# A change to a kernel

A Trainium2 kernel in raw Bass. Each change is traced through the code before it is run; then its result is given, and at the end why.

## The inputs

From the reference program:

~~~python
kernel_name = 'mk_cond_seq_d2_seqx_r4_d72e26'
~~~

The reference program's inputs, by name, type and shape:

~~~text
x: float32 [32, 256, 256]
cond_2048: float32 [32, 512]
mask_BxS_ff1: float32 [32, 256]
mask_BxS_ik0: int32 [32, 256]
L0_cond_norm_w: float32 [256]
L0_cond_norm_b: float32 [256]
L0_cond_q_w: float32 [256, 256]
L0_cond_q_b: float32 [256]
L0_cond_k_w: float32 [256, 256]
L0_cond_k_b: float32 [256]
L0_cond_v_w: float32 [256, 256]
L0_cond_v_b: float32 [256]
L0_cond_emb_w: float32 [512, 512]
L0_cond_emb_b: float32 [512]
L0_cond_sb_norm_w: float32 [256]
L0_cond_sb_norm_b: float32 [256]
L0_cond_out_w: float32 [256, 256]
L0_cond_out_b: float32 [256]
L1_cond_norm_scale: float32 [256]
L1_cond_norm_bias: float32 [256]
L1_cond_Wq: float32 [256, 256]
L1_cond_bq: float32 [256]
L1_cond_Wk: float32 [256, 256]
L1_cond_bk: float32 [256]
L1_cond_Wv: float32 [256, 256]
L1_cond_bv: float32 [256]
L1_cond_film_emb_W: float32 [512, 512]
L1_cond_film_emb_b: float32 [512]
L1_cond_film_norm_scale: float32 [256]
L1_cond_film_norm_bias: float32 [256]
L1_cond_film_out_W: float32 [256, 256]
L1_cond_film_out_b: float32 [256]
~~~

## The kernel

This version passes the check below. Parts that the changes do not touch are left out, as marked.

~~~python
from contextlib import ExitStack
import numpy as np
import concourse.bass as bass
from concourse import mybir
F32 = mybir.dt.float32
F32R = mybir.dt.float32r
I32 = mybir.dt.int32
ALU = mybir.AluOpType
ACT = mybir.ActivationFunctionType
AX = mybir.AxisListType
B = 32
T = 256
D = 256
H = 16
DH = 16
E = 512
EPS = 1e-5
# ... lines 18 to 30 stand in the diff
    return 16 * copies * (n // ring + 1)
# ... lines 32 to 37 stand in the diff
    yd = nc.dram_tensor("y_normed", (B, 128, 2, D), F32, kind="Internal").ap()
    with ExitStack() as ctx:
        def sb(name, shape, dt=F32, scope=ctx):
            return scope.enter_context(nc.sbuf_tensor("sb_" + name, shape, dt))
        def sem(name):
            return ctx.enter_context(nc.semaphore(name))
# ... lines 44 to 49 stand in the diff
        Wol = [sb(f"Wol{l}", [128, 2, D]) for l in range(2)]
        W0h, W0l = sb("W0h", [128, 3, 2, D]), sb("W0l", [128, 3, 2, D])
        W1h, W1l = sb("W1h", [128, 3, 2, D]), sb("W1l", [128, 3, 2, D])
        with ExitStack() as first:
            heads_of = [[sb(f"{c}s{i}", [128, 8, T], scope=first) for c in "QK"] for i in range(RING)]
            Qs, Ks = ([pair[w] for pair in heads_of] for w in range(2))
        later = [sb(f"v{i}", [128, 2, T]) for i in range(8 * RING)]
        Vp = [sb(f"Vp{i}", [128, 2, H, 17]) for i in range(RING)]
        ident = sb("ident", [128, 128])
        xt = [sb(f"xt{i}", [128, 2, D]) for i in range(2)]
        xn = sb("xn", [128, 2, D])
        xT = sb("xT", [128, 2, T])
        xT2 = sb("xT2", [128, 2, T])
        qp = [sb(f"qp{i}", [128, 2, 2, T]) for i in range(2)]
        yT = [sb(f"yT{i}", [128, 4, T]) for i in range(2)]
        yr = sb("yr", [128, 2, D])
        Yn = [sb(f"Yn{i}", [128, 2, D]) for i in range(2)]
        rb = sb("rb", [128, 5, D])
# ... lines 68 to 70 left out
        cm = [sb(f"cm{i}", [128, 2 * H]) for i in range(2)]
# ... lines 72 to 74 left out
        mv = sb("mv", [128, 4, 2])
        ve = sb("ve", [128, 4])
        rs = sb("rs", [128, 4])
# ... lines 78 to 82 left out
        bq = sb("bq", [128, 8])
        col = sb("col", [128, 2, 18])
        cT = sb("cT", [128, 4, B])
        FA = sb("FA", [128, 2, 2, B])
        FB = sb("FB", [128, 2, 2, B])
# ... lines 88 to 99 left out
        with ExitStack() as first:
            P = [sb(f"P{i}", [128, 1024], scope=first) for i in range(4)]
        last = [sb(f"w{i}", [128, 2, T]) for i in range(8)]
        with ExitStack() as first:
# ... lines 104 to 106 left out
            cond_sb = sb("cond", [B, 2 * D], scope=first)
# ... lines 108 to 110 left out
            ev = sb("ev", [128, 2, 4, B], scope=first)
            es = sb("es", [128, 2, 2 * D], scope=first)
            sum4 = sb("sum4", [128, B], scope=first)
# ... lines 114 to 121 left out
        y0 = [unit() for _ in range(3)]
# ... lines 123 to 134 left out
        R = [psT[0][:, 0:512], psT[0][:, 512:1024], psT[1][:, 0:512], psT[1][:, 512:1024],
             psM[0][:, :], psM[1][:, :], psY[:, :], psX[:, :]]
# ... lines 137 to 143 stand in the diff
        s_x = [sem(f"s_x{i}") for i in range(2)]
        s_st, s_rs, s_xn, s_xtr, s_xT, s_xl = (sem(f"s_{n}") for n in ("st", "rs", "xn", "xtr", "xT", "xl"))
        s_w0, s_w1 = sem("s_w0"), sem("s_w1")
        s_lw = [sem(f"s_lw{i}") for i in range(3)]
        s_qm, s_qf, s_hi, s_lo = (sem(f"s_{n}") for n in ("qm", "qf", "hi", "lo"))
        s_in = [[sem(f"s_{c}in{i}") for i in range(RING)] for c in "qk"]
        s_vm, s_vb, s_v = sem("s_vm"), sem("s_vb"), sem("s_v")
        s_sm, s_mx, s_cx, s_ct, s_cs = (sem(f"s_{n}") for n in ("sm", "mx", "cx", "ct", "cs"))
        s_cin = [sem(f"s_cin{i}") for i in range(2)]
        s_sT, s_ex, s_pv, s_ye, s_yt, s_yd, s_yr, s_y = (
            sem(f"s_{n}") for n in ("sT", "ex", "pv", "ye", "yt", "yd", "yr", "y"))
        s_yo = [sem(f"s_yo{i}") for i in range(2)]
# ... lines 156 to 162 stand in the diff
        e_kr = [sem(f"e_kr{i}") for i in range(2)]
        e_out = sem("e_out")
        (e_f0, e_f1, e_o0, e_o1, e_tr, e_k, e_q, e_v, e_kt, e_qt, e_kv, e_y) = (
            sem(f"e_{n}") for n in ("f0", "f1", "o0", "o1", "tr", "k", "q", "v", "kt", "qt", "kv", "y"))
        (e_u0, e_u1, e_t0, e_t1, e_xn, e_xT, e_ke, e_kn, e_vk, e_qe, e_yn) = (
            sem(f"e_{n}") for n in ("u0", "u1", "t0", "t1", "xn", "xT", "ke", "kn", "vk", "qe", "yn"))
        (e_h0, e_h1, e_x1, e_st0, e_st1, e_xl, e_dq, e_mk, e_mq, e_bd, e_ken, e_yd, e_ob) = (
            sem(f"e_{n}") for n in ("h0", "h1", "x1", "st0", "st1", "xl", "dq", "mk", "mq", "bd", "ken", "yd",
                                    "ob"))
        e_xb, e_xo, e_rs0, e_rs1, e_qs = (sem(f"e_{n}") for n in ("xb", "xo", "rs0", "rs1", "qs"))
        e_hh0, e_hh1, e_hl0, e_hl1, e_kd, e_kb, s_wo = (
            sem(n) for n in ("e_hh0", "e_hh1", "e_hl0", "e_hl1", "e_kd", "e_kb", "s_wo"))
# ... lines 175 to 184 left out
        def _(sp):
# ... lines 186 to 249 left out
            def second(t):
                freed(sp, t)
                if ok(t + 2):
                    load(t + 2)
                    yload(t + 2)
                if ok(t - 1):
                    n = t - 1
                    if n >= 2:
                        sp.wait_ge(e_mk, n - 1)
                    sp.dma_start(kr[n % 2][:, 0, :], nd[n:n + 1, :].to_broadcast([128, T])).then_inc(e_kr[n % 2], 16)
                if ok(t - 6):
                    n = t - 6
                    sp.wait_ge(e_ob, n + 1)
                    sp.dma_start(out[n].rearrange("(k p) d -> p k d", p=128), ob).then_inc(e_out, 16)
            for t in range(TURNS):
# ... lines 265 to 277 left out
                if t + 1 < RING:
# ... lines 279 to 282 left out
                    sp.wait_ge(s_md, 32)
                if t == B:
# ... lines 285 to 294 stand in the diff
        def _(g):
            g.memset(ph[:, :], -0.5).then_inc(p_pool, 1)
            g.wait_ge(p_pool, 1)
            g.memset(zero[:, :], 0.0).then_inc(p_pool, 1)
            def xnorm(n):
                g.wait_ge(s_st, 4 * n + 4)
                if n >= 1:
                    g.wait_ge(s_xn, n)
                k = slice(0, 2)
                g.tensor_scalar(ve[:, k], mv[:, k, 1], EPS, None, ALU.add).then_inc(s_rs, 1)
                g.wait_ge(s_rs, 3 * n + 1)
                g.tensor_tensor(rs[:, k], ve[:, k], ph[:, :], ALU.pow).then_inc(s_rs, 1)
# ... lines 307 to 316 left out
            def ynorm(n):
# ... lines 318 to 332 left out
            def split(n, w):
                g.wait_ge(s_qf, 2 * n + w + 1)
                g.tensor_scalar(qp[w][:, 0, :, :].bitcast(F32R), qp[w][:, 1, :, :], 1.0, 0.0, ALU.mult, ALU.add)\
                    .then_inc(s_hi, 1)
                g.wait_ge(s_hi, 2 * n + w + 1)
                g.tensor_tensor(qp[w][:, 1, :, :].bitcast(F32R), qp[w][:, 1, :, :], qp[w][:, 0, :, :], ALU.subtract)\
                    .then_inc(s_lo, 1)
            def csplit(n):
                g.wait_ge(s_mx, 8 * n + 8)
                if n >= 1:
                    g.wait_ge(s_ct, n)
                c = cm[n % 2][:, :].rearrange("p (j o k) -> p o j k", j=8, o=2)
                hi, lo = (cx[:, :, z, :].rearrange("p o (j k) -> p o j k", j=8) for z in range(2))
                g.tensor_scalar(hi.bitcast(F32R), c, 1.0, 0.0, ALU.mult, ALU.add).then_inc(s_cx, 1)
                g.wait_ge(s_cx, 2 * n + 1)
                g.tensor_tensor(lo.bitcast(F32R), c, hi, ALU.subtract).then_inc(s_cx, 1)
            def vmask(n):
                if n == 0:
                    g.wait_ge(p_act, 1)
                g.wait_ge(s_vb, n + 1)
                if n >= RING:
                    g.wait_ge(s_pv, 4 * (n - RING) + 4)
                for k in range(2):
                    ins = g.tensor_scalar(Vp[n % RING][:, k, :, 0:16], vb[:, k, :].rearrange("p (h d) -> p h d", d=DH),
                                          mT[:, k, n:n + 1], 1.0, ALU.mult, ALU.mult)
                ins.then_inc(s_v, 1)
# ... lines 359 to 410 left out
            def second(t):
# ... lines 412 to 423 left out
                    qs_(t - 2)
                    ken_(t - 2)
# ... lines 426 to 449 stand in the diff
            a.wait_ge(s_ld[0], 16 * LOADS[0])
            a.activation(ones[:, :, :].bitcast(F32R), fr[:, :, :], ACT.Identity)
            a.wait_ge(p_pe, 1)
            for k, dst in enumerate((mT, kT)):
                ins = a.activation(dst[:, :, :], psX[:, 2 * B * k:2 * B * k + 2 * B].rearrange("p (k b) -> p k b", k=2),
                                   ACT.Identity)
            ins.then_inc(p_act, 1)
            a.wait_ge(p_act, 1)
            def exps(t, i):
                n, g = stage(t, i, LAG_S)
                if ok(n):
                    G = 8 * n + g
# ... lines 462 to 468 stand in the diff
                    a.wait_ge(s_vm, n)
                a.activation(xT[:, :, :].bitcast(F32R), psX[:, :].rearrange("p (k t) -> p k t", k=2),
                             ACT.Identity).then_inc(s_xT, 1)
            def qk(n, w):
                a.wait_ge(s_qm, 2 * n + w + 1)
                if n >= 1:
                    a.wait_ge(s_in[w][(n - 1) % RING], landed(n - 1, RING, (4, 5)[w]))
                for o in range(2):
                    ins = a.activation(qp[w][:, 1, o, :], home("qk"[w], n)[:, T * o:T * o + T], ACT.Identity,
                                       bias=bq[:, 2 * w + o:2 * w + o + 1])
                ins.then_inc(s_qf, 1)
            def cturned(n):
                a.wait_ge(s_ct, n + 1)
# ... lines 482 to 492 stand in the diff
                    a.wait_ge(p_film, 22)
                if n >= 2:
                    a.wait_ge(e_h[l], n - 1)
                for d in range(2):
                    ins = a.activation(ub[l][n % 2][:, d, :], src[:, d, :], ACT.Identity,
                                       bias=FB[:, l, d, n:n + 1], scale=FA[:, l, d, n:n + 1])
                ins.then_inc(e_u[l], 1)
            def t_(n, l):
# ... lines 501 to 503 left out
                a.activation(th[l][n % 2], ub[l][n % 2], ACT.Tanh).then_inc(e_t[l], 1)
# ... lines 505 to 559 left out
            def second(t):
# ... lines 561 to 582 left out
                    xT_(t - 1)
                if ok(t - 5):
# ... lines 585 to 640 stand in the diff
            def stats(n, k):
                if k == 0:
                    v.wait_ge(s_x[n % 2], landed(n, 2))
                    if n >= 1:
                        v.wait_ge(s_xn, n)
# ... lines 646 to 651 stand in the diff
            v.tensor_scalar(mr3[:, :], irow[:, :], 1, None, ALU.is_equal).then_inc(p_mneg, 1)
            v.wait_ge(p_mneg, 1)
            v.tensor_scalar(keep[:, :], mr3[:, :], -1.0, 1.0, ALU.mult, ALU.add).then_inc(p_mneg, 1)
            v.wait_ge(p_mneg, 2)
            v.tensor_scalar(mr3[:, :], mr3[:, :], NEG, None, ALU.mult).then_inc(p_mneg, 1)
            v.tensor_scalar(mr2[:, :], mrow[:, :], -1.0, 1.0, ALU.mult, ALU.add).then_inc(p_ve, 1)
            v.wait_ge(p_ve, 1)
            v.tensor_scalar(mr2[:, :], mr2[:, :], -1000000.0, None, ALU.mult).then_inc(p_ve, 1)
            v.wait_ge(p_ve, 2)
            v.tensor_copy(mp[:, 0, :].bitcast(F32R), mr2[:, :]).then_inc(p_ve, 1)
            v.wait_ge(p_ve, 3)
            v.tensor_tensor(mp[:, 1, :].bitcast(F32R), mr2[:, :], mp[:, 0, :], ALU.subtract).then_inc(p_ve, 1)
            def first_weight(n):
                v.wait_ge(s_lw[n], 16)
                for k in range(2):
                    ins = v.tensor_scalar(W0h[:, n, k, :].bitcast(F32R), W[0][n][:, k, :], col[:, 0, k:k + 1], None,
                                          ALU.mult)
                ins.then_inc(s_w0, 1)
                v.wait_ge(s_w0, 2 * n + 1)
                for k in range(2):
                    ins = v.scalar_tensor_tensor(W0l[:, n, k, :].bitcast(F32R), W[0][n][:, k, :], col[:, 0, k:k + 1],
                                                 W0h[:, n, k, :], ALU.mult, ALU.subtract)
                ins.then_inc(s_w0, 1)
# ... lines 675 to 707 left out
            def out_weight(l, m):
                if m == 0:
                    v.tensor_copy(Woh[l][:, :, :].bitcast(F32R), Wo[l][:, :, :]).then_inc(s_wo, 1)
                else:
                    v.wait_ge(s_wo, 3 * l + 1)
                    v.tensor_tensor(Wol[l][:, m - 1, :].bitcast(F32R), Wo[l][:, m - 1, :], Woh[l][:, m - 1, :],
                                    ALU.subtract).then_inc(s_wo, 1)
            def for_later(m):
                if m < 10:
                    film(m)
                elif m < 22:
                    second_weight((m - 10) // 4, (m - 10) // 2 % 2, m % 2)
                elif m < 28:
                    out_weight((m - 22) // 3, (m - 22) % 3)
            def reduce(n, j):
# ... lines 723 to 730 stand in the diff
                    v.wait_ge(s_vm, n)
                v.tensor_tensor(xT2[:, :, :].bitcast(F32R), psX[:, :].rearrange("p (k t) -> p k t", k=2),
                                xT[:, :, :], ALU.subtract).then_inc(s_xl, 1)
            def vbias(n):
                v.wait_ge(s_vm, n + 1)
                if n == 0:
                    v.wait_ge(p_vb, 1)
                else:
                    v.wait_ge(s_v, n)
                v.tensor_tensor(vb[:, :, :], home("v", n).rearrange("p (k d) -> p k d", k=2),
                                rb[:, 0:1, :].to_broadcast([128, 2, D]), ALU.add).then_inc(s_vb, 1)
            def divide(n, k):
                v.wait_ge(s_yt, 2 * n + k + 1)
                if n >= 1:
                    v.wait_ge(s_y, n)
                ps = psY[:, :].rearrange("p (h d) -> p h d", d=32)
                v.reciprocal(rd[:, :], ps[:, :, 16]).then_inc(s_yd, 1)
                v.wait_ge(s_yd, 8 * n + 4 * k + 1)
                v.tensor_tensor(yr[:, k, :].rearrange("p (h d) -> p h d", d=DH), ps[:, :, 0:16],
                                rd[:, :].rearrange("p (h a) -> p h a", a=1).to_broadcast([128, H, DH]),
                                ALU.mult).then_inc(s_yd, 1)
            def ystats(n, k):
                v.wait_ge(s_yd, 8 * n + 4 * k + 2)
                v.bn_stats(st[:, 2 + k, :], yr[:, k, :]).then_inc(s_yd, 1)
                v.wait_ge(s_yd, 8 * n + 4 * k + 3)
                v.bn_aggr(mv[:, 2 + k, :], st[:, 2 + k, :]).then_inc(s_yd, 1)
# ... lines 757 to 844 left out
            def mq_(n):
# ... lines 846 to 848 left out
                v.tensor_reduce(qm[:, :], tq[n % 2].rearrange("p k (h d) -> p (k h) d", d=DH), AX.X, ALU.max,
                                negate=True).then_inc(e_mq, 1)
            def second(t):
# ... lines 852 to 873 left out
                if ok(t - 1):
# ... lines 875 to 932 stand in the diff
            def product(dst, lhs, rhs, o=None, r=None):
# ... lines 934 to 949 left out
            def column(dst, l, w):
                for o in range(2):
                    for k in range(2):
                        ins = pe.matmul(dst[:, o:o + 1], W[l][w][:, k, 128 * o:128 * o + 128],
                                        col[:, l, 2 + k:3 + k], start=(k == 0), stop=(k == 1))
                return ins
            def row(dst, l, w):
                for k in range(2):
                    ins = pe.matmul(dst, col[:, l, 2 + k:3 + k].to_broadcast([128, 128]), W[l][w][:, k, :],
                                    start=(k == 0), stop=(k == 1))
                return ins
            def embed(l):
                for k in range(4):
                    ins = pe.matmul(psT[0][32 * k:32 * k + 32, 512 * l:512 * l + 512], cT[:, k, :], EW[:, l, k, :],
                                    start=True, stop=True)
                return ins
# ... lines 966 to 972 stand in the diff
            pe.wait_ge(p_mneg, 2)
            for n, src in enumerate((mrow, keep)):
                for k in range(2):
                    c = 2 * B * n + B * k
# ... lines 977 to 1006 stand in the diff
                pe.wait_ge(s_ex, 8 * n + 2 * gr + 2)
# ... lines 1008 to 1040 stand in the diff
                ins.then_inc(s_yt, 1)
            def xturn(n):
                pe.wait_ge(s_xn, n + 1)
                if n == 2:
                    pe.wait_ge(s_qf, 4)
                elif n >= 3:
                    pe.wait_ge(s_vb, n)
                for d in range(2):
                    for k in range(2):
                        ins = pe.transpose(psX[:, 256 * d + 128 * k:256 * d + 128 * k + 128],
                                           xn[:, k, 128 * d:128 * d + 128], ident[:, :])
                ins.then_inc(s_xtr, 1)
            def qk(n, w):
                if w == 0:
# ... lines 1055 to 1073 stand in the diff
                elif n >= 1:
                    pe.wait_ge(e_u0, n)
                turned(r_f0, [y0[n % 3][:, i, :] for i in range(2)]).then_inc(e_f0, 1)
            def o0_(n):
# ... lines 1078 to 1082 left out
                elif n >= 1:
# ... lines 1084 to 1171 left out
            def second(t):
# ... lines 1173 to 1190 left out
                    y_(t - 3)
                if ok(t - 4):
# ... lines 1193 to 1279 stand in the diff
def by_d(arrays):
    return [np.moveaxis(np.asarray(a).reshape(*a.shape[:-1], 4, 2, 2, DH), (-3, -2, -1, -4), (-4, -3, -2, -1))
            .reshape(a.shape) for a in arrays]
def packed(inputs):
# ... lines 1284 to 1286 left out
    c = [layer(inputs, 0, "norm_w norm_b") + by_d(layer(inputs, 0, "q_b k_b"))
         + layer(inputs, 0, "emb_b sb_norm_w sb_norm_b v_b"),
         layer(inputs, 1, "norm_scale norm_bias bq bk film_emb_b film_norm_scale film_norm_bias bv")]
# ... lines 1290 to 1319 left out
~~~

## The check

Each version is built for the chip and then run in the instruction-level simulator with its race detector on. The run must end, and the outputs must be finite and agree with the reference within bounds. A version can fail by a data race, a semaphore race, a deadlock, NaN or inf, wrong values, a read of memory that it has not written, or a refusal by the build. The simulator fills memory that was never written with NaN and refuses most reads of bytes that still belong to an earlier tile.

## Change 1, to the kernel above

~~~diff
--- before.py
+++ after.py
@@ -18,13 +18,13 @@
 NEG = -1.0e30
 RING = 4
 LAG_M = 13
-LAG_S = 26
+LAG_S = 28
+UNITS = "R0 R1 S0 S1 R2 S2 S3 R3 R4 S4 R5 S5 R6 R7 S6 S7".split()
 LOADS = (4, 2, 1, 5)
-AFTER_LONG = (3, 5, 7)
 SHIFTS, MASKS = slice(3, 128, 32), slice(7, 128, 32)
 TURNS = B + 5
 ROUNDS = B + 6
-EARLY = {(B + 1, 6): 0, (B + 2, 4): 1}
+EARLY = 2
 def ok(n):
     return 0 <= n < B
 def landed(n, ring, copies=1):
@@ -32,6 +32,23 @@
 def stage(t, i, lag):
     s = 8 * t + i - lag
     return s // 8, s % 8
+def places():
+    place, had, count, b = {}, {}, {"R": 0, "S": 0}, 0
+    for t in range(TURNS):
+        for kind, i in UNITS:
+            n, j = stage(t, int(i), LAG_M if kind == "R" else LAG_S)
+            if not ok(n):
+                continue
+            count[kind] += 1
+            if count["S"] == 0:
+                b = 1 if count["R"] % 2 else 2
+            elif kind == "S" and count["R"] == 8 * B:
+                b = 0 if b == 1 else 1
+            else:
+                b = (b + 1) % 3
+            place[kind, n, j] = b, had.get(b)
+            had[b] = kind, n, j
+    return place, had
 def kernel_body(nc, x, cond, mask_f, mask_i, weights, emb, cols, rows, ident_d, diag_d, fill, out):
     md = nc.dram_tensor("mask_parts", (B, 2, T), F32, kind="Internal").ap()
     nd = nc.dram_tensor("key_mask", (B, T), F32, kind="Internal").ap()
@@ -44,6 +61,8 @@
         psT = [ctx.enter_context(nc.psum_tensor(f"psT{i}", [128, 1024], F32)) for i in range(2)]
         psMM = ctx.enter_context(nc.psum_tensor("psM", [128, 1024], F32))
         psM = [psMM[:, 512 * i:512 * i + 512] for i in range(2)]
+        pairs = [psT[0], psT[1], psMM]
+        place, at_last = places()
         psY = ctx.enter_context(nc.psum_tensor("psY", [128, 512], F32))
         psX = ctx.enter_context(nc.psum_tensor("psX", [128, 512], F32))
         Woh = [sb(f"Woh{l}", [128, 2, D]) for l in range(2)]
@@ -137,7 +156,7 @@
         r_v, r_q, r_kt, r_f0, r_f1, r_k, r_tr = (
             R[b].rearrange("p (k t) -> p k t", k=2) for b in (0, 2, 3, 4, 5, 6, 7))
         r_qt, r_o0, r_kv, r_o1 = r_q, r_f1, r_k, r_f0
-        apart = {("q", 0): R[0], ("k", 0): R[1], ("v", 0): R[2], ("q", 1): R[3], ("v", 1): R[1]}
+        apart = {("q", 0): R[0], ("k", 0): R[1], ("v", 0): R[2], ("q", 1): R[0], ("v", 1): R[1]}
         def home(what, n):
             return apart.get((what, n), psX[:, :])
         s_ld = [sem(f"s_ld{i}") for i in range(4)]
@@ -156,7 +175,7 @@
         p_ve, p_pe, p_act, p_pool, p_mneg, p_film = (
             sem(f"p_{n}") for n in ("ve", "pe", "act", "pool", "mneg", "film"))
         p_fill, p_vb, s_cond = sem("p_fill"), sem("p_vb"), sem("s_cond")
-        p_sum = sem("p_sum")
+        p_sum, p_zero = sem("p_sum"), sem("p_zero")
         s_md = sem("s_md")
         e_y0 = [sem(f"e_y0{i}") for i in range(3)]
         e_xr = [sem(f"e_xr{i}") for i in range(3)]
@@ -285,10 +304,10 @@
                     for n in range(2):
                         load(n)
                         yload(n)
-                for i in range(8):
-                    if (t, i) in EARLY:
-                        second(EARLY[t, i])
-            for t in range(len(EARLY), ROUNDS):
+                if t == B + 2:
+                    second(0)
+                    second(1)
+            for t in range(EARLY, ROUNDS):
                 second(t)
             sp.wait_ge(e_out, 16 * B)
         @block.gpsimd
@@ -426,24 +445,22 @@
                 if ok(t - 5):
                     hl_(t - 5)
             for t in range(TURNS):
-                for i in range(8):
-                    if (t, i) in EARLY:
-                        second(EARLY[t, i])
-                    if i == 2 and ok(t - 5):
-                        ynorm(t - 5)
-                    if i == 4 and ok(t):
-                        split(t, 0)
-                    if i == 5 and ok(t - 2):
-                        csplit(t - 2)
-                    if i == 6 and ok(t):
-                        split(t, 1)
-                    if (t, i) == (0, 2):
-                        xnorm(1)
-                    if i == 7 and t >= 1 and ok(t + 1):
-                        xnorm(t + 1)
-                    if i == 7 and ok(t):
-                        vmask(t)
-            for t in range(len(EARLY), ROUNDS):
+                if ok(t - 5):
+                    ynorm(t - 5)
+                if t == B + 2:
+                    second(0)
+                if ok(t - 2):
+                    csplit(t - 2)
+                if t == B + 2:
+                    second(1)
+                if ok(t - 1):
+                    vmask(t - 1)
+                if ok(t + 1):
+                    xnorm(t + 1)
+                if ok(t):
+                    split(t, 0)
+                    split(t, 1)
+            for t in range(EARLY, ROUNDS):
                 second(t)
         @block.scalar
         def _(a):
@@ -462,7 +479,7 @@
                     a.wait_ge(s_sT, G + 1)
                     if G >= 4:
                         a.wait_ge(s_pv, (G - 4) // 2 + 1)
-                    a.activation(P[G % 4][:, :], psT[G % 2][:, :], ACT.Exp).then_inc(s_ex, 1)
+                    a.activation(P[G % 4][:, :], pairs[place["S", n, g][0]][:, :], ACT.Exp).then_inc(s_ex, 1)
             def xturned(n):
                 a.wait_ge(s_xtr, n + 1)
                 if n >= 1:
@@ -482,11 +499,12 @@
                 if n >= 1:
                     a.wait_ge(s_cin[(n - 1) % 2], landed(n - 1, 2))
                 a.activation(ct[:, :].bitcast(F32R), psY[0:64, 0:128], ACT.Identity).then_inc(s_cs, 1)
-            def yturn(n, gr):
-                a.wait_ge(s_pv, 4 * n + gr + 1)
+            def yturn(n, half):
+                a.wait_ge(s_pv, 4 * n + 2 * half + 2)
                 if n >= 2:
                     a.wait_ge(s_yt, 2 * n - 2)
-                a.activation(yT[n % 2][:, gr, :], psY[:, 0:T], ACT.Identity).then_inc(s_ye, 1)
+                a.activation(yT[n % 2][:, 2 * half:2 * half + 2, :], psY[:, :].rearrange("p (g t) -> p g t", g=2),
+                             ACT.Identity).then_inc(s_ye, 1)
             def u_(n, l, src):
                 a.wait_ge(e_f[l], n + 1)
                 if n == 0:
@@ -585,56 +603,65 @@
                     hh_(t - 5, 1)
                 if ok(t - 4):
                     u_(t - 4, 1, r_f1)
-            def slot(t, i):
-                if (t, i) in ((0, 2), (0, 4)):
-                    a.wait_ge(p_pe, 1 + i // 2)
-                    a.wait_ge(s_ld[1], 16 * LOADS[1])
-                    for c in range(i - 2, i):
-                        ins = a.activation(bq[:, c:c + 1], psM[i // 2 - 1][:, c % 2:c % 2 + 1], ACT.Identity,
-                                           bias=col[:, 0, 4 + c:5 + c])
-                    ins.then_inc(p_act, 1)
-                    a.wait_ge(p_act, 1 + i // 2)
-                if (t, i) == (1, 4):
+            def biases(w):
+                a.wait_ge(p_pe, 2 + w)
+                a.wait_ge(s_ld[1], 16 * LOADS[1])
+                for c in range(2 * w, 2 * w + 2):
+                    ins = a.activation(bq[:, c:c + 1], psM[w][:, c % 2:c % 2 + 1], ACT.Identity, bias=col[:, 0, 4 + c:5 + c])
+                ins.then_inc(p_act, 1)
+                a.wait_ge(p_act, 2 + w)
+            def embedded(l):
+                a.wait_ge(p_pe, 6 + l)
+                a.activation(es[:, l, :], psT[0][:, 512 * l:512 * l + 512], ACT.Identity).then_inc(p_act, 1)
+            def gathered():
+                a.wait_ge(p_pe, 8)
+                a.activation(ev[:, :, :, :], psT[0][:, 0:8 * B].rearrange("p (l o b) -> p l o b", l=2, o=4), ACT.Identity)
+                for o in range(2):
+                    a.activation(bq[:, 4 + o:5 + o], psT[0][:, 256 + o:257 + o], ACT.Identity,
+                                 bias=col[:, 1, 6 + o:7 + o])
+                    ins = a.activation(bq[:, 6 + o:7 + o], psT[0][:, 258 + o:259 + o], ACT.Identity,
+                                       bias=col[:, 1, 16 + o:17 + o])
+                ins.then_inc(p_act, 1)
+            for t in range(TURNS):
+                if ok(t):
+                    xturned(t)
+                if t == 0:
+                    biases(0)
+                if t == 2:
+                    embedded(1)
+                if t == B + 2:
+                    second(0)
+                exps(t, 0)
+                if ok(t - 4):
+                    yturn(t - 4, 0)
+                exps(t, 1)
+                exps(t, 2)
+                if t == B + 2:
+                    second(1)
+                exps(t, 3)
+                if ok(t):
+                    qk(t, 0)
+                if t == 1:
                     a.wait_ge(p_pe, 5)
-                    a.activation(tc[:, :, :], psM[1][:, 0:4 * B].rearrange("p (k b) -> p k b", k=4), ACT.Tanh,
+                    a.activation(tc[:, :, :], psY[:, 0:4 * B].rearrange("p (k b) -> p k b", k=4), ACT.Tanh,
                                  scale=0.5).then_inc(p_act, 1)
-                if (t, i) in ((1, 7), (2, 1)):
-                    l = 1 - i // 7
-                    a.wait_ge(p_pe, 6 + l)
-                    a.activation(es[:, l, :], psT[0][:, 512 * l:512 * l + 512], ACT.Identity).then_inc(p_act, 1)
-                if (t, i) == (2, 6):
-                    a.wait_ge(p_pe, 8)
-                    a.activation(ev[:, :, :, :], psT[1][:, 0:8 * B].rearrange("p (l o b) -> p l o b", l=2, o=4),
-                                 ACT.Identity)
-                    for o in range(2):
-                        a.activation(bq[:, 4 + o:5 + o], psT[1][:, 512 + o:513 + o], ACT.Identity,
-                                     bias=col[:, 1, 6 + o:7 + o])
-                        ins = a.activation(bq[:, 6 + o:7 + o], psT[1][:, 514 + o:515 + o], ACT.Identity,
-                                           bias=col[:, 1, 16 + o:17 + o])
-                    ins.then_inc(p_act, 1)
-                if i == 0 and ok(t - 4):
+                exps(t, 4)
+                if ok(t - 4):
                     yturn(t - 4, 1)
-                if i == 1 and ok(t):
-                    xturned(t)
-                if i == 2 and ok(t - 4):
-                    yturn(t - 4, 2)
-                if i == 3 and ok(t):
-                    qk(t, 0)
-                if i == 4 and ok(t - 4):
-                    yturn(t - 4, 3)
-                if i == 5 and ok(t):
+                if ok(t - 2):
+                    cturned(t - 2)
+                if t == 0:
+                    biases(1)
+                exps(t, 5)
+                if ok(t):
                     qk(t, 1)
-                if i == 6 and ok(t - 3):
-                    yturn(t - 3, 0)
-                if i == 7 and ok(t - 2):
-                    cturned(t - 2)
-                exps(t, i)
-            for t in range(TURNS):
-                for i in range(8):
-                    if (t, i) in EARLY:
-                        second(EARLY[t, i])
-                    slot(t, i)
-            for t in range(len(EARLY), ROUNDS):
+                exps(t, 6)
+                exps(t, 7)
+                if t == 1:
+                    embedded(0)
+                if t == 2:
+                    gathered()
+            for t in range(EARLY, ROUNDS):
                 second(t)
         @block.vector
         def _(v):
@@ -646,6 +673,7 @@
                 v.bn_stats(st[:, k, :], xt[n % 2][:, k, :]).then_inc(s_st, 1)
                 v.wait_ge(s_st, 4 * n + 2 * k + 1)
                 v.bn_aggr(mv[:, k, :], st[:, k, :]).then_inc(s_st, 1)
+            v.memset(psY[:, T:2 * T], 0.0).then_inc(p_zero, 1)
             stats(0, 0)
             stats(0, 1)
             v.wait_ge(s_ld[0], 16 * LOADS[0])
@@ -723,8 +751,8 @@
                 v.wait_ge(s_sm, 8 * n + j + 1)
                 if n >= 2 and j == 0:
                     v.wait_ge(s_cx, 2 * n - 2)
-                v.tensor_reduce(cm[n % 2][:, 4 * j:4 * j + 4], psMM[:, :].rearrange("p (k t) -> p k t", k=4),
-                                AX.X, ALU.max, negate=True).then_inc(s_mx, 1)
+                scores = pairs[place["R", n, j][0]][:, :].rearrange("p (k t) -> p k t", k=4)
+                v.tensor_reduce(cm[n % 2][:, 4 * j:4 * j + 4], scores, AX.X, ALU.max, negate=True).then_inc(s_mx, 1)
             def xlow(n):
                 v.wait_ge(s_xT, n + 1)
                 if n >= 1:
@@ -875,58 +903,70 @@
                     xl_(t - 1)
                 if ok(t - 3):
                     yd_(t - 3)
-            def slot(t, i):
-                if (t, i) == (0, 2):
-                    v.wait_ge(p_pe, 4)
-                    v.tensor_tensor(rb[:, 0, :], rb[:, 0, :], psY[:, 0:256], ALU.add).then_inc(p_vb, 1)
-                if (t, i) == (1, 4):
-                    v.tensor_reduce(sum4[:, :], ident[:, :].rearrange("p (j b) -> p b j", j=4), AX.X, ALU.add)\
-                        .then_inc(p_sum, 1)
-                    v.wait_ge(p_act, 4)
-                    v.scalar_tensor_tensor(cT[:, :, :], tc[:, :, :], 1.0,
-                                           psM[1][:, 0:4 * B].rearrange("p (k b) -> p k b", k=4),
-                                           ALU.add, ALU.mult).then_inc(p_film, 1)
-                    v.wait_ge(p_film, 1)
-                    v.tensor_scalar(cT[:, :, :], cT[:, :, :], 0.5, None, ALU.mult).then_inc(p_film, 1)
-                if (t, i) == (3, 0):
-                    v.wait_ge(p_pe, 9)
-                    v.tensor_tensor(rb[:, 2, :], rb[:, 2, :], psT[0][:, 0:256], ALU.add).then_inc(p_ve, 1)
+            def maxima(t, i):
                 n, j = stage(t, i, LAG_M)
                 if ok(n):
                     reduce(n, j)
-                if i == 0 and ok(t - 5):
-                    divide(t - 5, 1)
-                if i == 1 and ok(t):
+            def first_turn():
+                first_weight(1)
+                stats(1, 0)
+                stats(1, 1)
+                v.wait_ge(s_rs, 6)
+                v.wait_ge(s_xtr, 1)
+                for k in range(2):
+                    ins = v.tensor_scalar(xn[:, k, :], xt[1][:, k, :], mv[:, k, 0:1], rs[:, k:k + 1],
+                                          ALU.subtract, ALU.mult)
+                ins.then_inc(s_xn, 1)
+                first_weight(2)
+                v.wait_ge(p_pe, 4)
+                v.tensor_tensor(rb[:, 0, :], rb[:, 0, :], psY[:, 0:256], ALU.add).then_inc(p_vb, 1)
+            def swish():
+                v.tensor_reduce(sum4[:, :], ident[:, :].rearrange("p (j b) -> p b j", j=4), AX.X, ALU.add)\
+                    .then_inc(p_sum, 1)
+                v.wait_ge(p_act, 4)
+                v.scalar_tensor_tensor(cT[:, :, :], tc[:, :, :], 1.0, psY[:, 0:4 * B].rearrange("p (k b) -> p k b", k=4),
+                                       ALU.add, ALU.mult).then_inc(p_film, 1)
+                v.wait_ge(p_film, 1)
+                v.tensor_scalar(cT[:, :, :], cT[:, :, :], 0.5, None, ALU.mult).then_inc(p_film, 1)
+            for t in range(TURNS):
+                if t == 3:
+                    v.wait_ge(p_pe, 9)
+                    v.tensor_tensor(rb[:, 2, :], rb[:, 2, :], psT[0][:, 512:768], ALU.add).then_inc(p_ve, 1)
+                maxima(t, 0)
+                maxima(t, 1)
+                if ok(t):
                     xlow(t)
-                if (t, i) == (0, 1):
-                    first_weight(1)
-                    stats(1, 0)
-                    stats(1, 1)
-                    v.wait_ge(s_rs, 6)
-                    v.wait_ge(s_xtr, 1)
-                    for k in range(2):
-                        ins = v.tensor_scalar(xn[:, k, :], xt[1][:, k, :], mv[:, k, 0:1], rs[:, k:k + 1],
-                                              ALU.subtract, ALU.mult)
-                    ins.then_inc(s_xn, 1)
-                    first_weight(2)
-                if i == 2 and ok(t - 5):
+                if t == 0:
+                    first_turn()
+                maxima(t, 2)
+                if t >= 1 and ok(t + 1):
+                    stats(t + 1, 0)
+                if ok(t - 5):
                     ystats(t - 5, 1)
-                if i == 7 and ok(t):
+                if t == 1:
+                    swish()
+                maxima(t, 3)
+                if t >= 4:
+                    for_later(t - 4)
+                maxima(t, 4)
+                if t >= 1 and ok(t + 1):
+                    stats(t + 1, 1)
+                if t == B + 2:
+                    second(0)
+                maxima(t, 5)
+                if t == B + 2:
+                    second(1)
+                maxima(t, 6)
+                if ok(t - 4):
+                    divide(t - 4, 0)
+                maxima(t, 7)
+                if ok(t - 4):
+                    ystats(t - 4, 0)
+                if ok(t):
                     vbias(t)
-                if i in (3, 5) and t >= 1 and ok(t + 1):
-                    stats(t + 1, i // 2 - 1)
-                if i == 4 and ok(t - 4):
-                    divide(t - 4, 0)
-                if i == 6 and ok(t - 4):
-                    ystats(t - 4, 0)
-                if i in (2, 4, 6) and t >= 5:
-                    for_later(3 * (t - 5) + i // 2 - 1)
-            for t in range(TURNS):
-                for i in range(8):
-                    if (t, i) in EARLY:
-                        second(EARLY[t, i])
-                    slot(t, i)
-            for t in range(len(EARLY), ROUNDS):
+                if ok(t - 4):
+                    divide(t - 4, 1)
+            for t in range(EARLY, ROUNDS):
                 second(t)
         @block.tensor
         def _(pe):
@@ -966,7 +1006,7 @@
             def gather(l):
                 for o in range(4):
                     c = 4 * B * l + B * o
-                    ins = pe.matmul(psT[1][:, c:c + B], es[:, l, 128 * o:128 * o + 128], sum4[:, :], start=True,
+                    ins = pe.matmul(psT[0][:, c:c + B], es[:, l, 128 * o:128 * o + 128], sum4[:, :], start=True,
                                     stop=True)
                 return ins
             pe.wait_ge(s_ld[0], 16 * LOADS[0])
@@ -977,30 +1017,44 @@
                     ins = pe.transpose(psX[:, c:c + B], src[:, 128 * k:128 * k + 128], ident[0:B, 0:B])
             ins.then_inc(p_pe, 1)
             pe.wait_ge(p_act, 1)
-            def scores(n, g):
-                G = 8 * n + g
+            def freed_pair(kind, n, j):
+                b, before = place[kind, n, j]
+                if before:
+                    k, m, i = before
+                    pe.wait_ge(s_mx if k == "R" else s_ex, 8 * m + i + 1)
+                return pairs[b]
+            def scores(t, i):
+                n, g = stage(t, i, LAG_S)
+                if not ok(n):
+                    return
                 if g == 0:
                     pe.wait_ge(s_cin[n % 2], landed(n, 2))
-                if G >= 2:
-                    pe.wait_ge(s_ex, G - 1)
+                if 8 * n + g == 0:
+                    pe.wait_ge(p_act, 7)
+                    pe.wait_ge(p_ve, 5)
+                    pe.wait_ge(p_pool, 3)
+                pair = freed_pair("S", n, g)
                 for m in range(2):
                     for o in range(2):
                         p, c = 64 * o, 512 * o + 256 * m
-                        ins = pe.matmul(psT[G % 2][:, c:c + 256],
+                        ins = pe.matmul(pair[:, c:c + 256],
                                         Ks[n % RING][p:p + 64, g, 128 * m:128 * m + 128].bitcast(F32R),
                                         Qs[n % RING][p:p + 64, g, :].bitcast(F32R), start=True, stop=True)
                 ins.then_inc(s_sT, 1)
-            def rowmax(n, j):
+            def rowmax(t, i):
+                n, j = stage(t, i, LAG_M)
+                if not ok(n):
+                    return
                 if j == 0:
                     pe.wait_ge(s_in[0][n % RING], landed(n, RING, 4))
                     pe.wait_ge(s_in[1][n % RING], landed(n, RING, 5))
-                if 8 * n + j >= 1:
-                    pe.wait_ge(s_mx, 8 * n + j)
+                if 8 * n + j == 0:
+                    pe.wait_ge(s_vb, 1)
+                pair = freed_pair("R", n, j)
                 for k in range(2):
                     for o in range(2):
-                        p = 64 * o
-                        ins = pe.matmul(psM[o][:, 256 * k:256 * k + 256],
-                                        Qs[n % RING][p:p + 64, j, 128 * k:128 * k + 128].bitcast(F32R),
+                        p, c = 64 * o, 512 * o + 256 * k
+                        ins = pe.matmul(pair[:, c:c + 256], Qs[n % RING][p:p + 64, j, 128 * k:128 * k + 128].bitcast(F32R),
                                         Ks[n % RING][p:p + 64, j, :].bitcast(F32R), start=True, stop=True)
                 ins.then_inc(s_sm, 1)
             def values(n, gr):
@@ -1008,33 +1062,33 @@
                 if gr == 0:
                     pe.wait_ge(s_v, n + 1)
                     if n >= 1:
-                        pe.wait_ge(s_yd, 8 * n - 6)
-                if gr == 1 and ok(n + 1):
-                    pe.wait_ge(s_cs, n + 2)
-                elif gr == 2 and n >= 1:
-                    pe.wait_ge(s_yd, 8 * n - 2)
-                elif gr >= 1:
-                    pe.wait_ge(s_ye, 4 * n + gr)
+                        pe.wait_ge(s_yd, 8 * n - 2)
+                    else:
+                        pe.wait_ge(s_cs, 2)
+                if gr == 2:
+                    pe.wait_ge(s_ye, 2 * n + 1)
                 for m in range(2):
                     for j in range(4):
                         Pj = P[(8 * n + 2 * gr + j // 2) % 4]
-                        c0 = 512 * (j % 2) + 256 * m
-                        ins = pe.matmul(psY[32 * j:32 * j + 17, 0:T], Vp[n % RING][:, m, 4 * gr + j, :],
+                        c0, y0 = 512 * (j % 2) + 256 * m, T * (gr % 2)
+                        ins = pe.matmul(psY[32 * j:32 * j + 17, y0:y0 + T], Vp[n % RING][:, m, 4 * gr + j, :],
                                         Pj[:, c0:c0 + 256], start=(m == 0), stop=(m == 1))
                 ins.then_inc(s_pv, 1)
             def cturn(n):
                 pe.wait_ge(s_cx, 2 * n + 2)
-                if n >= 1:
-                    pe.wait_ge(s_ye, 4 * n - 3)
+                if n >= 2:
+                    pe.wait_ge(s_ye, 2 * n - 2)
+                elif n >= 1:
+                    pe.wait_ge(s_cs, n)
                 pe.transpose(psY[0:64, 0:128], cx[:, :, :, :].rearrange("p o c k -> p (o c k)"), ident[:, :])\
                     .then_inc(s_ct, 1)
             def yturn(n, k):
-                if k == 0:
-                    pe.wait_ge(s_ye, 4 * n + 4)
-                elif ok(n + 1):
-                    pe.wait_ge(s_ye, 4 * n + 6)
+                if k == 1:
+                    pe.wait_ge(s_yd, 8 * n + 2)
+                elif ok(n + 2):
+                    pe.wait_ge(s_cs, n + 3)
                 else:
-                    pe.wait_ge(s_yd, 8 * n + 2)
+                    pe.wait_ge(s_ye, 2 * n + 2)
                 for q in range(4):
                     ins = pe.transpose(psY[:, 128 * q:128 * q + 128], yT[n % 2][:, q, 128 * k:128 * k + 128],
                                        ident[:, :])
@@ -1055,19 +1109,24 @@
                     pe.wait_ge(s_xl, n + 1)
                 elif n >= 2:
                     pe.wait_ge(s_qf, 2 * n + 1)
+                if n == 0:
+                    pe.wait_ge(s_w0, 2 * w + 2)
                 for o in range(2):
                     ins = product(home("qk"[w], n)[:, 256 * o:256 * o + 256], (W0h[:, w, :, :], W0l[:, w, :, :]), (xT, xT2), o=o)
                 ins.then_inc(s_qm, 1)
             def vals(n):
                 if n >= 1:
                     pe.wait_ge(s_qf, 2 * n + 2)
+                else:
+                    pe.wait_ge(s_w0, 6)
                 for k in range(2):
                     dst = home("v", n)[:, 256 * k:256 * k + 256]
                     ins = product(dst, (xT, xT2), (W0h[:, 2, :, :], W0l[:, 2, :, :]), o=k)
                 ins.then_inc(s_vm, 1)
             def f0_(n):
                 if n == 0:
-                    pe.wait_ge(s_mx, 8 * B)
+                    kind, m, i = at_last[2]
+                    pe.wait_ge(s_mx if kind == "R" else s_ex, 8 * m + i + 1)
                 pe.wait_ge(e_y0[n % 3], landed(n, 3))
                 if n >= 7:
                     pe.wait_ge(e_ob, n - 6)
@@ -1193,87 +1252,103 @@
                     f1_(t - 4)
                 if ok(t - 2):
                     qt_(t - 2)
-            def slot(t, i):
-                if (t, i) == (0, 1):
-                    pe.wait_ge(s_ld[1], 16 * LOADS[1])
-                if (t, i) == (0, 1):
-                    pe.wait_ge(s_lw[0], 16)
-                    column(psM[0][:, 0:2], 0, 0).then_inc(p_pe, 1)
-                if (t, i) == (0, 5):
-                    pe.wait_ge(s_lw[1], 16)
-                    column(psM[1][:, 0:2], 0, 1).then_inc(p_pe, 1)
-                    pe.wait_ge(s_lw[2], 16)
-                    row(psY[:, 0:256], 0, 2).then_inc(p_pe, 1)
-                if t == 0 and i in (2, 4, 6):
-                    pe.wait_ge(s_w0, i)
-                if (t, i) == (1, 3):
-                    pe.wait_ge(s_cond, 16)
-                    pe.wait_ge(p_act, 3)
-                    for k in range(4):
-                        ins = pe.transpose(psM[1][:, B * k:B * k + B], cond_sb[:, 128 * k:128 * k + 128],
-                                           ident[0:B, 0:B])
-                    ins.then_inc(p_pe, 1)
-                if (t, i) == (1, 5):
+            def first_column():
+                pe.wait_ge(s_ld[1], 16 * LOADS[1])
+                pe.wait_ge(s_lw[0], 16)
+                column(psM[0][:, 0:2], 0, 0).then_inc(p_pe, 1)
+            def second_column():
+                pe.wait_ge(s_lw[1], 16)
+                column(psM[1][:, 0:2], 0, 1).then_inc(p_pe, 1)
+                pe.wait_ge(s_lw[2], 16)
+                pe.wait_ge(p_zero, 1)
+                row(psY[:, 0:256], 0, 2).then_inc(p_pe, 1)
+            def conditions():
+                pe.wait_ge(s_cond, 16)
+                pe.wait_ge(p_vb, 1)
+                for k in range(4):
+                    ins = pe.transpose(psY[:, B * k:B * k + B], cond_sb[:, 128 * k:128 * k + 128], ident[0:B, 0:B])
+                ins.then_inc(p_pe, 1)
+            def embeddings(step):
+                if step == 0:
+                    pe.wait_ge(s_qf, 3)
                     pe.wait_ge(p_act, 4)
                     pe.wait_ge(p_film, 2)
-                if (t, i) == (3, 2):
-                    pe.wait_ge(p_act, 7)
-                    pe.wait_ge(p_ve, 5)
-                    pe.wait_ge(p_pool, 3)
-                n, j = stage(t, i, LAG_M)
-                if ok(n) and i in AFTER_LONG:
-                    rowmax(n, j)
-                m, g = stage(t, i, LAG_S)
-                if ok(m):
-                    scores(m, g)
-                if ok(n) and i not in AFTER_LONG:
-                    rowmax(n, j)
-                if (t, i) == (1, 7):
                     pe.wait_ge(s_ld[2], 16 * LOADS[2])
                     embed(0).then_inc(p_pe, 1)
-                if (t, i) == (2, 1):
+                elif step == 1:
                     pe.wait_ge(s_vb, 2)
                     embed(1).then_inc(p_pe, 1)
-                if (t, i) == (2, 3):
+                elif step == 2:
                     pe.wait_ge(s_ld[3], 16 * LOADS[3])
                     pe.wait_ge(p_act, 5)
                     pe.wait_ge(p_sum, 1)
                     gather(0)
-                    column(psT[1][:, 512:514], 1, 1)
-                if (t, i) == (2, 5):
+                    column(psT[0][:, 256:258], 1, 1)
+                elif step == 3:
                     pe.wait_ge(p_act, 6)
                     gather(1)
-                    column(psT[1][:, 514:516], 1, 2).then_inc(p_pe, 1)
-                if (t, i) == (2, 7):
-                    row(psT[0][:, 0:256], 1, 0).then_inc(p_pe, 1)
-                if i == 0 and ok(t):
+                    column(psT[0][:, 258:260], 1, 2).then_inc(p_pe, 1)
+                else:
+                    row(psT[0][:, 512:768], 1, 0).then_inc(p_pe, 1)
+            for t in range(TURNS):
+                if t == B + 2:
+                    second(0)
+                rowmax(t, 0)
+                rowmax(t, 1)
+                scores(t, 0)
+                if ok(t):
                     xturn(t)
-                if i == 0 and ok(t - 5):
-                    yturn(t - 5, 1)
-                if i == 1 and ok(t - 4):
+                if t == 2:
+                    embeddings(1)
+                if ok(t - 4):
+                    values(t - 4, 0)
+                    values(t - 4, 1)
+                scores(t, 1)
+                rowmax(t, 2)
+                scores(t, 2)
+                if t == B + 2:
+                    second(1)
+                if t == 0:
+                    first_column()
+                if ok(t):
+                    qk(t, 0)
+                if t == 1:
+                    conditions()
+                if t == 2:
+                    embeddings(2)
+                scores(t, 3)
+                rowmax(t, 3)
+                if ok(t - 4):
                     values(t - 4, 2)
-                if i == 2 and ok(t):
-                    qk(t, 0)
-                if i == 3 and ok(t - 4):
+                rowmax(t, 4)
+                scores(t, 4)
+                if ok(t - 4):
                     values(t - 4, 3)
-                if i == 4 and ok(t - 4):
+                rowmax(t, 5)
+                scores(t, 5)
+                rowmax(t, 6)
+                if ok(t - 2):
+                    cturn(t - 2)
+                if ok(t):
+                    qk(t, 1)
+                if t == 0:
+                    second_column()
+                if t == 2:
+                    embeddings(3)
+                if ok(t - 4):
                     yturn(t - 4, 0)
-                if i == 4 and ok(t):
-                    qk(t, 1)
-                if i == 5 and ok(t - 3):
-                    values(t - 3, 0)
-                if i == 6 and ok(t - 2):
-                    cturn(t - 2)
-                if i == 6 and ok(t):
+                rowmax(t, 7)
+                scores(t, 6)
+                scores(t, 7)
+                if ok(t):
                     vals(t)
-                if i == 7 and ok(t - 3):
-                    values(t - 3, 1)
-            for t in range(TURNS):
-                for i in range(8):
-                    if (t, i) in EARLY:
-                        second(EARLY[t, i])
-                    slot(t, i)
-            for t in range(len(EARLY), ROUNDS):
+                if ok(t - 4):
+                    yturn(t - 4, 1)
+                if t == 1:
+                    embeddings(0)
+                if t == 2:
+                    embeddings(4)
+            for t in range(EARLY, ROUNDS):
                 second(t)
 def layer(inputs, l, names):
     return [inputs[f"L{l}_cond_{n}"] for n in names.split()]
~~~

### Trace

1. Hunks in order.
 - Constants: LAG_S 26 to 28, UNITS, EARLY=2; AFTER_LONG goes.
 - `places()` gives each rowmax (R) and scores (S) unit a bank pair and its previous user.
 - `pairs` = psT[0], psT[1], psMM.
 - q of item 1 moves from R[3] to R[0].
 - p_zero is added, with a memset of psY[:, T:2T].
 - SP: `second(0)` and `second(1)` sit at t == B+2.
 - Pool: the turn is reordered.
 - ScalarE: `exps` reads its placed pair; `yturn` copies two groups at once, so s_ye counts 2 per item; start work becomes functions.
 - VectorE: `reduce` reads the placed pair; `divide(t-4,1)` moves to the turn's end; `for_later` runs once per turn.
 - TensorE: `freed_pair`, new psY waits, conditions in psY, embeddings in psT[0], unrolled turn.

2. Does the issue order agree with UNITS? TensorE calls R0 R1 S0 S1 R2 S2 S3 R3 R4 S4 R5 S5 R6 R7 S6 S7, the same list. The first R is at (1,5); R alternates pairs 1 and 2 up to (3,4), 16 units, ending on pair 2. The first S is at (3,4), pair 0, with no previous user. Pair 0 then carries embeddings, closed by `pe.wait_ge(p_act, 7)` and `pe.wait_ge(p_ve, 5)`.

3. Pair 1 before its first R: v of item 0 is in R[2], closed by `pe.wait_ge(s_vb, 1)`. Pair 2 before its first R: the bias columns in psM are read by ScalarE. Item 0 must land (s_in) first. Its DMA follows split(0,·), hence s_qf = 2, and ScalarE passed `a.wait_ge(p_act, 2 + w)` = 3 before qk(0,1). Both bias reads are therefore finished.

4. q of item 1 now overwrites R[0], where q of item 0 was. The printed `pe.wait_ge(s_xl, n + 1)` needs xlow(1), which needs s_xT = 2, from xturned(1), queued on ScalarE behind qk(0,0) and qk(0,1). The Trainium skill's ScalarE queue is strict FIFO, and the code already puts one increment on the last of several activations. R[1] holds k of item 0, then v of item 1 after s_qf 4.

5. Embeddings: embed(0) in psT[0] bank 0 waits s_qf 3, so q of item 1 has been read. embed(1) in bank 1 waits s_vb 2. gather(0) waits p_act 5, gather(1) and the later row wait behind p_act 6. p_pe runs 1, 2, 3, 4 (row), 5 (conditions), 6, 7, 8, 9; p_act runs 1, 2, 3, 4 (tanh), 5, 6, 7. Each printed wait matches. `gathered` reads bank 0 while `row` may write bank 1: separate banks.

6. Conditions in psY: p_vb 1 frees the row data. Tanh reads, then VectorE after p_act 4. cturn(0) writes there at t = 2 behind s_cx 2, which needs s_mx 8; the reduces follow `v.wait_ge(p_film, 1)` on VectorE. Ordered.

7. psY halves. `yturn` copies all 128 partitions although values writes 17 of each 32. Is the rest written? The lower half was filled by row(psY[:, 0:256]) and the upper half by the memset; row waits p_zero 1. Later the transposes fill all 512 columns. The surplus columns are not used by `ps[:, :, 0:17]` reads. Starts with m == 0 clear the bank's bits per quadrant, but the other half's group is then already closed.

8. psY chain for item n, at t = n+4.
 - values(n,0) waits s_yd 8n-2 = divide(n-1,1) finished; n = 0 waits s_cs 2.
 - gr 2 waits s_ye 2n+1.
 - cturn(n+2) waits s_ye 2(n+2)-2 = 2n+2.
 - yturn(n,0) waits s_cs n+3, for cturned(n+2).
 - yturn(n,1) waits s_yd 8n+2.
 For n = 30 and 31 no cturn follows, and s_ye 2n+2 serves. yT is reused after s_yt 2n-2. All readers are covered.

9. Deadlock in a middle turn. Units wait on the one three back: S2 on E0, S3 on E1, R4 on E2, S4 on E3, R6 on E4, S6 on E5; the other units wait on reduces or on the previous turn. E0 and E1 need s_pv 4n+1 (values 0), E2 and E3 need 4n+2, E4 and E5 need 4n+3 (values 2), E6 and E7 need 4n+4. TensorE issues values 0 and 1 before S1, values 2 before R4, values 3 before R5. values 2 needs s_ex 8n+6 = E0 and E1, whose scores precede it. ScalarE's `yturn` half 0 follows E0 and needs values 1; half 1 follows E4 and needs values 3. No cycle there.

10. VectorE and Pool: csplit(t-2) needs the reduce at (t,4); vmask(t-1) needs the previous turn's vbias; vbias(t) needs s_v t, from this turn's vmask. xnorm(t+1) needs stats after maxima 4. divide(t-4,0) follows maxima 6 and needs yturn 0, issued before R7. ynorm(t-5) needs ystats(t-5,1), after maxima 2. All advance. In turn 0, first_turn supplies s_w0 4 and 6 and s_st 8 before its p_pe 4 wait, and second_column precedes vals(0).

11. The tail. From the first S, indices count modulo 3: 7 units in turn 3, then 29 × 16 = 464, then turn 33 at indices 471 to 479. The last R, (33,4), is index 479, pair 2. So at_last[2] is ("R",31,7), and f0_ waits s_mx 256, the old value. After it S takes pairs 1 and 0 only: S(33,4) replaces index 478, R(31,6); S(33,5) replaces index 477, an S. psM is thus free for the second layer. S ends at (35,3) and ystats(31,1) is at t = 36, the last turn.

12. `second(0)` starts at S step 244 (item 30, g 4), as it formerly did at (33,6). `second(1)` on TensorE now comes after step 246, formerly 250. Units of the second layer reuse Q/K ring memory; the unit assignment and most of `second` are left out, so nothing can be claimed against them. Items 28 and 29 (slots 0 and 1) are finished by then.

13. for_later(t-4) gives m = 0 to 27 by t = 31, before turn 34; film's p_film 22 is met at t = 13. Local `y0` inside values shadows only there. The PSUM read operands are plain fp32 views.

14. No fault follows from the printed lines. The riskiest new access is the S write into a pair last read by another engine, closed by `pe.wait_ge(s_mx if k == "R" else s_ex, 8 * m + i + 1)`. The leftover doubt is the earlier `second(1)` against ring memory. A pass is expected.

Verdict before the run: it passes the check (chance of passing: 77 in 100).

### Result

The version passed the check. It also gave the right result on a Trainium2 chip.

## Why change 1 passed

A near version read memory that it had not written, or went out of bounds:

~~~text
RuntimeError: Attempt to read data for psum tensor psY (id: 4) accessed memory that's partially uninitialized
~~~

From that version to this one:

~~~diff
--- before.py
+++ after.py
@@ -176,5 +176,5 @@
             sem(f"p_{n}") for n in ("ve", "pe", "act", "pool", "mneg", "film"))
         p_fill, p_vb, s_cond = sem("p_fill"), sem("p_vb"), sem("s_cond")
-        p_sum = sem("p_sum")
+        p_sum, p_zero = sem("p_sum"), sem("p_zero")
         s_md = sem("s_md")
         e_y0 = [sem(f"e_y0{i}") for i in range(3)]
@@ -674,4 +674,5 @@
                 v.wait_ge(s_st, 4 * n + 2 * k + 1)
                 v.bn_aggr(mv[:, k, :], st[:, k, :]).then_inc(s_st, 1)
+            v.memset(psY[:, T:2 * T], 0.0).then_inc(p_zero, 1)
             stats(0, 0)
             stats(0, 1)
@@ -1260,4 +1261,5 @@
                 column(psM[1][:, 0:2], 0, 1).then_inc(p_pe, 1)
                 pe.wait_ge(s_lw[2], 16)
+                pe.wait_ge(p_zero, 1)
                 row(psY[:, 0:256], 0, 2).then_inc(p_pe, 1)
             def conditions():
~~~

The place that could most easily break is ScalarE's widened `yturn`. It copies `psY[:, :]`, 128 partitions by 512 columns, after two groups of `values`. Each matmul there writes `psY[32 * j:32 * j + 17, y0:y0 + T]`, so 15 of every 32 partitions are not written by it.

In columns 0 to 255 those partitions were filled by `row(psY[:, 0:256], 0, 2)`. Columns 256 to 511 have no printed earlier writer except `v.memset(psY[:, T:2 * T], 0.0).then_inc(p_zero, 1)`. TensorE's `pe.wait_ge(p_zero, 1)` before `row` puts the memset ahead of that bank write and of the later `values`.

The near version lacks exactly the semaphore, the memset and the wait. Its message names `psY` as "partially uninitialized". The reading instruction is not named; it is likely item 0's first `yturn`, where the gap partitions of the upper half were never written.

For later items the `yturn` transposes have filled all 512 columns. The surplus values become columns outside `ps[:, :, 16]` and `ps[:, :, 0:16]`, so they do not reach the result.

The deciding rule, that a copy out of PSUM such as this one may not read memory never written, comes from the check and the message. This version passed in the simulator and gave the right result on the chip; the near version on a chip is not run.

The trace in hindsight. Step 7 decided it: it asked whether the partitions beyond 17 of each 32 are written, and closed this with `row` below, the memset above and the wait on p_zero.

Two details are false. Step 7 cites "`ps[:, :, 0:17]` reads"; the code reads `ps[:, :, 16]` and `ps[:, :, 0:16]`, the same 17 columns. Step 12 says second(1) comes "after step 246, formerly 250"; at (34, 4) the old step is 8·34 + 4 − 26 = 250, and `second` ran before that slot, so formerly after 249.

Step 12's doubt about ring memory and step 13's p_film 22 rest on left-out lines. The passing run settles the earlier `second(1)` for the check.

To carry over. When a copy out of PSUM is widened over columns that matmuls fill on only some partitions, find for each column half who first writes the remaining partitions, and which wait puts that write before the matmuls and the copy.
